# A change to a kernel

A Trainium2 kernel in raw Bass. Each change is traced through the code before it is run; then its result is given, and at the end why.

## The inputs

From the reference program:

~~~python
kernel_name = 'mk_hybrid_d2_jaxref_r8_3f3c28'
~~~

The reference program's inputs, by name, type and shape:

~~~text
L0_attn_a_x: float32 [4, 1024, 128]
L0_attn_a_W_in: float32 [128, 128]
L0_attn_a_b_in: float32 [128]
L0_attn_a_log_A: float32 [16, 8]
L0_attn_a_B_p: float32 [16, 8]
L0_attn_a_C_p: float32 [16, 8]
L0_attn_a_W_out: float32 [128, 128]
L0_attn_a_b_out: float32 [128]
L0_attn_a_gamma: float32 [128]
L0_attn_a_beta: float32 [128]
L0_attn_b_Wq: float32 [128, 128]
L0_attn_b_bq: float32 [128]
L0_attn_b_Wk: float32 [128, 128]
L0_attn_b_bk: float32 [128]
L0_attn_b_Wv: float32 [128, 128]
L0_attn_b_bv: float32 [128]
L0_ffn_gate: float32 [128, 8]
L0_ffn_experts_w1: float32 [8, 128, 512]
L0_ffn_experts_w2: float32 [8, 512, 128]
L0_ffn_experts_w3: float32 [8, 128, 512]
L1_attn_a_Wq: float32 [128, 128]
L1_attn_a_bq: float32 [128]
L1_attn_a_Wk: float32 [128, 128]
L1_attn_a_bk: float32 [128]
L1_attn_a_Wv: float32 [128, 128]
L1_attn_a_bv: float32 [128]
L1_attn_a_Wp: float32 [128, 128]
L1_attn_a_bp: float32 [128]
L1_attn_a_rel_bias_table: float32 [32, 16]
L1_attn_b_w_qkv: float32 [128, 3072]
L1_attn_b_w_out: float32 [1024, 128]
L1_attn_b_ln_g: float32 [128]
L1_attn_b_ln_b: float32 [128]
L1_attn_b_mem_beta: float32 [1, 16, 1, 1]
L1_ffn_w_router: float32 [128, 4]
L1_ffn_w_v: float32 [4, 128, 1024]
L1_ffn_w_proj: float32 [4, 512, 128]
~~~

## The kernel

This version passes the check below. Parts that the changes do not touch are left out, as marked.

~~~python
from contextlib import ExitStack
import concourse.bass as bass
from concourse import mybir
F32 = mybir.dt.float32
U32 = mybir.dt.uint32
I32 = mybir.dt.int32
ALU = mybir.AluOpType
ACT = mybir.ActivationFunctionType
AX_X = mybir.AxisListType.X
P = 128
BATCH, SEQ = 4, 1024
NT = BATCH * SEQ // P
CT = 4
CHUNK = CT * P
# ... lines 15 to 19 left out
    def sb(self, name, shape, dt=F32):
        return self.ctx.enter_context(self.nc.sbuf_tensor(f"{self.prefix}_{name}", shape, dt))
    def ps(self, name, shape, dt=F32):
# ... lines 23 to 45 left out
def bl(ap, n):
    return ap.unsqueeze(2).to_broadcast([ap.shape[0], ap.shape[1], n])
# ... lines 48 to 73 left out
        last = nc.vector.bn_stats(raw[:, k, :], tile_of(g.X, c * CT + k))
    ch.link(last)
    for k in range(CT):
        last = nc.vector.bn_aggr(g.mv4[:, k, :], raw[:, k, :])
    ch.link(last)
    return nc.vector.tensor_copy(g.MV[:, bass.ds(c * CT, CT), :], g.mv4[:])
def ssm_layer(nc, g, x, w_in_t, b_in, log_a, b_p, c_p, w_out_t, b_out, gamma, beta):
    with ExitStack() as ctx:
# ... lines 82 to 101 left out
        made, params_turned, params_ready, e_ready, setup = (s.sem(n) for n in ("made", "params_turned", "params_ready", "e_ready", "setup"))
# ... lines 103 to 110 left out
        with nc.Block() as block:
# ... lines 112 to 123 left out
            def _(pool):
                nc.gpsimd.memset(g.ident[:], 0.0).then_inc(made, 1)
# ... lines 126 to 142 left out
            def _(act):
# ... lines 144 to 163 left out
                def copy_turned(c):
# ... lines 165 to 167 left out
                    nc.scalar.activation(xt[:, c % 2, :], ps_t[c % 2][:], ACT.Copy).then_inc(xt_ready, 1)
# ... lines 169 to 211 left out
            def _(pe):
# ... lines 213 to 229 left out
                def output(c):
                    pe.wait_ge(y_ready, c + 1)
                    for k in range(CT):
                        last = nc.tensor.matmul(ps_o[c % 2][:, k, :], y[:, c % 2, k * P:k * P + P], woc[:], start=False, stop=True,
                                                skip_group_check=True)
# ... lines 235 to 237 left out
                nc.tensor.transpose(ps_o[1][:, 0, 0:4], params[:], g.ident[0:4, 0:4]).then_inc(params_turned, 1)
# ... lines 239 to 256 left out
            def _(dve):
# ... lines 258 to 272 left out
                def constants():
# ... lines 274 to 281 left out
                    nc.vector.tensor_copy(decay[:], cols[:, 4:5].to_broadcast([P, CHUNK])).then_inc(setup, 1)
                    dve.wait_ge(setup, 5)
                def scan(c):
# ... lines 285 to 289 left out
                    first = 0.0 if c % 2 == 0 else y[:, 0, CHUNK - 1:CHUNK]
                    nc.vector.tensor_tensor_scan(y[:, c % 2, :], decay[:], bh[:, c % 2, :], first, ALU.mult, ALU.add).then_inc(y_ready, 1)
# ... lines 292 to 351 left out
def expert_layer(nc, g, name, experts, top, weights, gate_w, up_of, down, result=None):
# ... lines 353 to 356 left out
    SLOTS = K + E - 1
# ... lines 358 to 362 left out
    with ExitStack() as ctx:
# ... lines 364 to 371 left out
        first = s.sb("first", [P, NT])
# ... lines 373 to 379 left out
        tiles, done, start = s.sb("tiles", [P, E]), s.sb("done", [P, E]), s.sb("start", [P, E])
# ... lines 381 to 388 left out
        sums, codes = s.sb("sums", [P, top, SLOTS]), s.sb("codes", [P, top, SLOTS])
        held, past_mid, tok, second, spare = (s.sb(n, [P, SLOTS]) for n in ("held", "past_mid", "tok", "second", "spare"))
# ... lines 391 to 401 left out
        ps = s.ps("ps", [P, 8, 512])
# ... lines 403 to 409 left out
        S = {n: s.sem(n) for n in names}
# ... lines 411 to 422 left out
        with nc.Block() as block:
            @block.sync
            def _(sp):
# ... lines 426 to 435 left out
                if result is not None:
                    for c in range(NC_):
                        if pool_adds(c):
                            sp.wait_ge(S["x_ready"], c + 1 if top == 2 else c // 2 + 1)
# ... lines 440 to 444 left out
            def _(pool):
# ... lines 446 to 469 left out
                pool.sem_inc(S["made"], 1)
# ... lines 471 to 488 left out
                for c in range(NC_):
                    if pool_adds(c):
# ... lines 491 to 500 left out
                        nc.gpsimd.tensor_tensor(xc, xc, got[:, top - 1, c * CT:c * CT + CT, :], ALU.add).then_inc(S["x_ready"], 1)
            @block.scalar
            def _(act):
# ... lines 504 to 506 left out
                nc.scalar.activation(gate_wide[:, 0:E], gate_w[:], ACT.Copy).then_inc(S["gate_ready"], 1)
                def logits_copied(b):
                    act.wait_ge(S["lg_ready"], 4 * b + 4)
                    nc.scalar.activation(turned_lg[:, b, :], ps[:, 4 + b, :], ACT.Copy).then_inc(S["lg_copied"], 1)
                for c in range(NC_):
# ... lines 512 to 514 left out
                    nc.scalar.activation(xt[:, c % 4, :], ps[:, c % 4, :], ACT.Copy).then_inc(S["xt_ready"], 1)
# ... lines 516 to 519 left out
                nc.scalar.activation(later_bf[:], later[:], ACT.Copy).then_inc(S["later_ready"], 1)
# ... lines 521 to 528 left out
                def turned_rows(n):
                    act.wait_ge(S["x_turned"], n + 1)
                    nc.scalar.activation(xst[:, n % 2, :], ps[:, 4, 0:P], ACT.Copy).then_inc(S["xst_ready"], 1)
# ... lines 532 to 536 left out
                def up_weights(n):
                    e = nc.values_load(table_e[0:1, n:n + 1], engines=(mybir.EngineType.Activation,), min_val=0, max_val=E - 1,
                                       skip_runtime_bounds_check_because="table_e counts the experts that end before a slot and is cut at E - 1 by VectorE")
                    if n >= WS:
                        act.wait_ge(S["u_ready"], n - WS + 1)
                    nc.scalar.activation(up_w[:, n % WS, :], up_of(e), ACT.Copy).then_inc(S["up_copied"], 1)
# ... lines 543 to 560 left out
            def _(pe):
# ... lines 562 to 604 left out
                def turn_rows(n):
# ... lines 606 to 608 left out
                    nc.tensor.transpose(ps[:, 4, 0:P], xs[:, n % XS, :], g.ident[:]).then_inc(S["x_turned"], 1)
# ... lines 610 to 627 left out
                for n in range(SLOTS):
# ... lines 629 to 635 left out
                    up(n, CHUNK, 2 + n % 2).then_inc(S["u_ready"], 1)
# ... lines 637 to 644 left out
            def _(dve):
# ... lines 646 to 712 left out
                nc.vector.tensor_copy(token_at[:], tok[:]).then_inc(S["table_ready"], 1)
# ... lines 714 to 717 left out
                nc.vector.tensor_tensor(result_at[:], tok[:], spare[:], ALU.add).then_inc(S["place_ready"], 1)
# ... lines 719 to 723 left out
                def hidden(n):
                    dve.wait_ge(S["silu_ready"], n + 1)
                    dve.wait_ge(S["u_ready"], n + 1)
# ... lines 727 to 750 left out
                def measure(c):
                    if pool_adds(c):
                        dve.wait_ge(S["x_ready"], c + 1 if top == 2 else c // 2 + 1)
# ... lines 754 to 768 left out
def landmark_layer(nc, g, wq, bq, wk, bk, wv, bv):
# ... lines 770 to 775 left out
    with ExitStack() as ctx:
# ... lines 777 to 783 left out
        nmx, sums, rs = s.sb("nmx", [P, NT, 2]), s.sb("sums", [P, NT, 2]), s.sb("rs", [P, NT, 2])
# ... lines 785 to 792 left out
        loaded, made, spread = (s.sem(n) for n in ("loaded", "made", "spread"))
# ... lines 794 to 802 left out
        with nc.Block() as block:
# ... lines 804 to 834 left out
            def _(act):
                nc.scalar.activation(std[:], g.MV[:, :, 1], ACT.Sqrt, bias=g.eps[:, 0:1]).then_inc(std_ready, 1)
                def copy_xt(c):
                    act.wait_ge(turned, c + 1)
                    nc.scalar.activation(xt[:, c // 2 % 2, c % 2, :], ps_o[:].rearrange("p a b -> p (a b)"), ACT.Copy).then_inc(xt_ready, 1)
# ... lines 840 to 846 left out
                def copy_eqt(k):
# ... lines 848 to 851 left out
                    nc.scalar.activation(eqt[:, b % 2, h * CT:h * CT + CT, :], ps_t[:], ACT.Copy).then_inc(eqt_ready, 1)
# ... lines 853 to 864 left out
            def _(pe):
# ... lines 866 to 879 left out
                def sum_tile(n):
# ... lines 881 to 892 left out
                    nc.tensor.transpose(ps_t[:, n % CT, :], eq[:, n % 4, :], g.ident[:]).then_inc(summed, 1)
# ... lines 894 to 915 left out
                nc.tensor.matmul(ps_sum[:, 1, 0:3 * P], g.ones[0:1, :], brow[:].rearrange("p a b -> p (a b)"), start=True, stop=True).then_inc(spread, 1)
# ... lines 917 to 943 left out
            def _(dve):
# ... lines 945 to 947 left out
                for c in range(AHEAD):
# ... lines 949 to 952 left out
                    if c == 0:
                        dve.wait_ge(spread, 1)
                        nc.vector.tensor_copy(bias[:], ps_sum[:, 1, 0:3 * P]).then_inc(spread, 1)
                dve.wait_ge(spread, 2)
# ... lines 957 to 1017 left out
def causal_layer(nc, g, wq, bq, wk, bk, wv, bv, wp, bp, table, wq_sw, bq_sw, wk_sw, bk_sw, rope, onehot):
    H, D = 16, 8
# ... lines 1020 to 1135 left out
    with ExitStack() as ctx:
# ... lines 1137 to 1157 left out
        pt = s.sb("pt", [P, 8, CHUNK])
        ysb, yrs = s.sb("ysb", [P, 2, CHUNK]), s.sb("yrs", [P, TB, G4])
        yy = s.sb("yy", [P, TB, P])
        oT = s.sb("oT", [P, SEQ])[:]
# ... lines 1162 to 1167 left out
        ps = s.ps("ps", [P, 8, 512])
# ... lines 1169 to 1187 left out
        st_ready, bias_added, p_ready, pv_done = (s.sem(n) for n in ("st_ready", "bias_added", "p_ready", "pv_done"))
# ... lines 1189 to 1200 left out
        with nc.Block() as block:
            @block.sync
            def _(sp):
# ... lines 1204 to 1223 left out
                def stack(u):
# ... lines 1225 to 1229 left out
                    heads = slice(gr * G4, gr * G4 + G4)
                    q_rows = dram_pieces[0][b % 2].rearrange("a d h t -> (a d) h t")[:, heads]
                    k_rows = dram_pieces[1][b % 2].rearrange("d c h t -> (d c) h t")[:, heads]
                    sp.dma_start(stacks[0:KD, u % 3, 0], q_rows.unsqueeze(1).to_broadcast([NP * D, NP, G4, SEQ])).then_inc(stacks_loaded[u % 3], 16)
                    for a in range(NP):
                        sp.dma_start(stacks[a * NP * D:(a + 1) * NP * D, u % 3, 1], k_rows).then_inc(stacks_loaded[u % 3], 16)
# ... lines 1236 to 1244 left out
                sp.dma_start(dram_toeplitz, bass.AP(dram_bias.tensor, P - 1, [[384, H], [-1, P], [1, W2]])).then_inc(toeplitz_stored, 16)
# ... lines 1246 to 1248 left out
            def _(pool):
# ... lines 1250 to 1257 left out
                nc.gpsimd.memset(vp[:, :, :, :, D:D + 1], 1.0).then_inc(filled, 1)
# ... lines 1259 to 1292 left out
            def _(act):
                nc.scalar.activation(norm_std[:], g.MV[:, :, 1], ACT.Sqrt, bias=g.eps[:, 0:1]).then_inc(std_ready, 1)
                def turn_bias(gr, n):
                    heads = slice(gr * G4 // 2, gr * G4 // 2 + G4 // 2)
                    turned = slot_row(n).rearrange("p (h r w) -> p r h w", r=2, w=W2)
                    act.wait_ge(slot_filled, n + 1)
                    nc.scalar.activation(bias_kp[:, 0, heads], turned[:, 0], ACT.Copy).then_inc(bias_copied, 1)
                    nc.scalar.activation(bias_kd[:, heads], turned[:, 1], ACT.Copy).then_inc(bias_copied, 1)
                    act.wait_ge(bias_rest1, gr + 1)
                    nc.scalar.activation(bias_kp[:, 1, heads], bias_rest[:, gr], ACT.Copy).then_inc(bias2, 1)
                def turn_x(b, n):
                    act.wait_ge(slot_filled, n + 1)
                    nc.scalar.activation(xt[:], slot_row(n), ACT.Copy).then_inc(xt_ready, 1)
                    act.wait_ge(xt_ready, b + 1)
                    act.sem_inc(slot_free[n % 2], 1)
                def split(b, side, part):
# ... lines 1309 to 1312 left out
                    for h, cols in enumerate(halves_of(b)):
                        if part == 0:
                            act.wait_ge(full_ready, projected(b, side, (h + 1) * len(parts_of(b)) // len(halves_of(b)) - 1))
                            nc.scalar.activation(piece[:, 0, cols], full[:, cols], ACT.Copy).then_inc(piece1, 1)
                        if part == 2:
                            act.wait_ge(rest1, pieces_made(b, side, h))
                            nc.scalar.activation(piece[:, 1, cols], full[:, cols], ACT.Copy).then_inc(piece2, 1)
                def values(b, n):
                    act.wait_ge(slot_filled, n + 1)
                    nc.scalar.activation(vp[:, b % 2, :, :, 0:D], slot(n).rearrange("p a (t h d) -> p (a t) h d", t=CT, d=D), ACT.Copy).then_inc(vp_ready, 1)
                    act.wait_ge(vp_ready, b + 1)
                    act.sem_inc(slot_free[n % 2], 1)
                def scores(u, bi, j0):
                    lo, mid, hi = span(*blocks[bi])
                    c0 = blocks[bi][0] * CHUNK
                    for j in range(j0, j0 + 2):
# ... lines 1329 to 1337 left out
                        nc.scalar.activation(pt[:, i % 8, lo - c0:hi - c0], ps[:, tile_bank(i), lo - c0:hi - c0], ACT.Exp, scale=SCALE).then_inc(p_ready, 1)
                def copy_y(u, bi):
# ... lines 1340 to 1343 left out
                    nc.scalar.activation(ysb[:, k % 2, :], ps[:, 7, :], ACT.Copy).then_inc(y_copied, 1)
                def turn_y(b, n):
                    act.wait_ge(slot_filled, n + 1)
                    nc.scalar.activation(oT, slot_row(n), ACT.Copy).then_inc(oT_ready, 1)
# ... lines 1348 to 1351 left out
            def _(pe):
# ... lines 1353 to 1356 left out
                nc.tensor.transpose(ps[:, S0, 0:5], brows[:], g.ident[0:5, 0:5]).then_inc(brows_turned, 1)
                pe.wait_ge(table_loaded, 16 * 2)
                pe.wait_ge(filled, 2)
                nc.tensor.matmul(ps[0:H, 0, 0:384], table_sb[:, :], pick_sb, start=True, stop=True).then_inc(slot_filled, 1)
# ... lines 1361 to 1405 left out
                def lower(u, n):
                    pe.wait_ge(m_ready, u + 1)
                    claim(n)
                    nc.tensor.transpose(slot_row(n)[0:ROWS, 0:P], m_all[:], g.ident[:]).then_inc(slot_filled, 1)
                def scores(u, bi, j0):
# ... lines 1411 to 1419 left out
                    for j in range(j0, j0 + 2):
                        i = u * NS + bi * G4 + j
                        if i >= NSB:
                            pe.wait_ge(p_ready, i - NSB + 1)
# ... lines 1424 to 1430 left out
                def products(u, bi):
# ... lines 1432 to 1440 left out
                    for j in range(G4):
                        i = u * NS + bi * G4 + j
                        pe.wait_ge(p_ready, i + 1)
                        nc.tensor.matmul(ps[32 * j:32 * j + D + 1, 7, lo - c0:hi - c0], vp[:, b % 2, kt, gr * G4 + j, :], pt[:, i % 8, lo - c0:hi - c0],
                                         start=(kt == 0), stop=(kt == 4 * q4 + 3), skip_group_check=True).then_inc(pv_done, 1)
                def gather_y(u, n):
                    pe.wait_ge(y_copied, 2 * u + 2)
                    claim(n)
                    for k in range(TB):
                        last = nc.tensor.transpose(slot_row(n)[:, k * P:k * P + P], ysb[:, k // CT, k % CT * P:k % CT * P + P], g.ident[:])
                    last.then_inc(slot_filled, 1)
                def turn_y(b, n):
                    pe.wait_ge(yy_ready, (b + 1) * NG)
                    claim(n)
                    for k in range(TB):
                        last = nc.tensor.transpose(slot_row(n)[:, k * P:k * P + P], yy[:, k, :], g.ident[:])
                    last.then_inc(slot_filled, 1)
                def out(b, n):
                    pe.wait_ge(oT_ready, b + 1)
                    claim(n)
                    for h in range(2):
                        for k in range(CT):
                            last = nc.tensor.matmul(slot(n)[:, h, k * P:k * P + P], oT[:, h * CHUNK + k * P:h * CHUNK + k * P + P], w[:, 5, :],
# ... lines 1464 to 1468 left out
            def _(dve):
                ch = Chain(dve, chain)
                nc.vector.tensor_copy(ident_bf[:], g.ident[:]).then_inc(ident_ready, 1)
# ... lines 1472 to 1474 left out
                def turn_x(b, n):
                    if b == 0:
# ... lines 1477 to 1480 left out
                        nc.vector.tensor_copy(bias_rows, ps[0:H, 0, 0:384]).then_inc(bias_made, 1)
# ... lines 1482 to 1486 left out
                        nc.vector.tensor_copy(bv_wide[:], bv_col.to_broadcast([P, P])).then_inc(bv_spread, 1)
# ... lines 1488 to 1521 left out
                def turn_bias(gr, n):
                    heads = slice(gr * G4 // 2, gr * G4 // 2 + G4 // 2)
                    turned = slot_row(n).rearrange("p (h r w) -> p r h w", r=2, w=W2)
                    dve.wait_ge(bias_copied, 2 * gr + 2)
                    nc.vector.tensor_tensor(bias_rest[:, gr], turned[:, 0], bias_kp[:, 0, heads], ALU.subtract).then_inc(bias_rest1, 1)
# ... lines 1527 to 1529 left out
                    nc.vector.tensor_tensor(bias_kp[:, 2, heads], bias_rest[:, gr], bias_kp[:, 1, heads], ALU.subtract).then_inc(bias_split, 1)
# ... lines 1531 to 1571 left out
                def gather_y(u, n):
# ... lines 1573 to 1577 left out
                    ch.link(nc.vector.reciprocal(yrs[:], turned[:, :, :, D]))
                    nc.vector.tensor_tensor(yy[:, :, gr * G4 * D:gr * G4 * D + G4 * D].rearrange("p t (j d) -> p t j d", d=D),
                                            turned[:, :, :, 0:D], yrs[:].unsqueeze(3).to_broadcast([P, TB, G4, D]), ALU.mult).then_inc(yy_ready, 1)
                    dve.wait_ge(yy_ready, u + 1)
                    dve.sem_inc(slot_free[n % 2], 1)
                def out(b, n):
# ... lines 1584 to 1589 left out
                    if b == BATCH - 1:
# ... lines 1591 to 1600 left out
def memory_layer(nc, g, wq, wk, wv, w_out, ln_g, ln_b, mem_beta, rope):
    H, D, SEG = 16, 64, 32
    W = SEQ // SEG
    QH = 4
    NQ = H // QH
    PB = QH // 2
    SCALE = D ** -0.5
    E1 = D + 1
    PR, NU, SC = 0, PB * E1, 2 * PB * E1
    UP, OT = 4, 192
    N = W * NQ
    LEARNED = N - NQ
    GROUP = 4 * NQ
    with ExitStack() as ctx:
        s = Scope(nc, ctx, "im")
        norm = Norm(nc, g, s)
        w2 = s.sb("w2", [P, 2, H // 2, P])
        wv_s = s.sb("wv", [P, H * D])
        wo = s.sb("wo", [P, H // 2, P])
        lncol = s.sb("lncol", [P, 2])
        cs = s.sb("cs", [P, 2, SEG])
        mask = s.sb("mask", [P, PB, SEG])
        gate = s.sb("gate", [P, 3, H])
        xn = s.sb("xn2", [P, 2, CT, P])
        XT = s.sb("xt_all", [P, W, BATCH * SEG])
        ee, rr, below = s.sb("ee", [P, 4 * P]), s.sb("rr", [P, 4 * P]), s.sb("below", [P, 4 * P])
        t1, t2, mates = s.sb("t1", [P, 4 * P]), s.sb("t2", [P, 2, 4 * P]), s.sb("mates", [P, 2, 4 * P])
        rope_qk = s.sb("rope_qk", [P, 2, 2 * PB, P])
        el = s.sb("el", [P, 3, 2 * PB, P])
        mem = s.sb("mem", [P, NQ, BATCH, PB, E1])
        lift = s.sb("lift", [P, NQ, 2, QH * D])
        uu = s.sb("uu", [P, 2, QH, E1])
# ... lines 1633 to 1640 stand in the diff
        raw = s.sb("raw", [P, BATCH, 6])
        ps = s.ps("ps", [P, 8, 512])
        b_qk, b_lift = ps[:, 2, :], ps[:, 3, :]
        b_up = ps[:, UP:UP + BATCH, 0:PB * E1]
        b_ot = ps[:, UP:UP + PB, OT:OT + P]
# ... lines 1646 to 1652 stand in the diff
        def both_banks(first, width):
            return ps[:, 0:2, first:first + width]
        def pairs(ap):
            return ap.rearrange("p (e k) d -> p e k d", e=2)
        def over(ap, n):
            return ap.rearrange("p (e k) -> p e k", e=2).unsqueeze(3).to_broadcast([P, 2, PB, n])
        def sorted_heads(ap):
            return ap.rearrange("p (k e) d -> p e k d", e=2)
        prev_view, num_view = (both_banks(c, PB * E1).rearrange("p e (k d) -> p e k d", k=PB) for c in (PR, NU))
        score_view = both_banks(SC, PB * SEG)
        def values_of(j):
            return lift[:, j % NQ, 0].rearrange("p (h d) -> p h d", h=QH)
        parts = [(i, PB * q) for i in range(W // 4) for q in range(NQ)]
        products, added_in, stats_in = {}, {}, {}
        for p, (i, first) in enumerate(parts):
            for b in range(BATCH):
                slot = GROUP * (i + 1) + 4 + (2 * first + b) // (1 if i < W // 4 - 2 else 2)
                if i == W // 4 - 1:
                    slot = N + 1 + first // PB
                products.setdefault(slot, []).append((p, b))
            added_in[slot + 1] = p
            if p % NQ == NQ - 1 and i < W // 4 - 1:
                for b in range(BATCH):
                    stats_in[slot + 2 + b] = (i, b)
        adds_by = [sum(at <= k for at in added_in) for k in range(N + 7)]
        def idle(*_):
            pass
        with nc.Block() as block:
            @block.sync
            def _(sp):
# ... lines 1683 to 1690 left out
                for k in range(N):
# ... lines 1692 to 1697 left out
            def _(pool):
                nc.gpsimd.memset(mask[:], 0.0).then_inc(S["made"], 1)
                for b in range(BATCH):
                    pool.wait_ge(S["made"], b + 1)
                    nc.gpsimd.affine_select(out=mask[32 * b:32 * b + 32], in_=mask[32 * b:32 * b + 32], compare_op=ALU.is_ge, fill=-1.0e30,
                                            base=0, pattern=[[0, PB], [-1, SEG]], channel_multiplier=1).then_inc(S["made"], 1)
                pool.wait_ge(S["made"], 5)
                nc.gpsimd.memset(mem[:], 0.0).then_inc(S["made"], 1)
                pool.wait_ge(S["made"], 6)
                nc.gpsimd.memset(mem[:, :, :, :, D:E1], 1.0e-6).then_inc(S["made"], 1)
# ... lines 1708 to 1732 stand in the diff
                    new = pairs(uu[:, j % 2, :, 0:D])
                    nc.gpsimd.tensor_tensor(new, new, sorted_heads(values_of(j)), ALU.subtract).then_inc(S["u_ready"], 1)
                def rotate(k):
                    if k >= 2:
                        pool.wait_ge(S["scored"], k - 1)
# ... lines 1738 to 1741 left out
                    pool.wait_ge(S["below_exp"], k + 1)
                    if k >= 3:
                        pool.wait_ge(S["recalled"], k - 2)
                    nc.gpsimd.tensor_tensor(el[:, k % 3].rearrange("p a b -> p (a b)"), ee[:], rr[:], ALU.add).then_inc(S["el_ready"], 1)
                for k in range(N + 3):
# ... lines 1747 to 1753 stand in the diff
                        rotate(k)
            @block.scalar
            def _(act):
                norm.act_std(act)
                act.wait_ge(S["rows_loaded"], 32)
                for c in range(2 * BATCH):
                    b, h = c // 2, c % 2
                    act.wait_ge(S["turned"], c + 1)
                    nc.scalar.activation(XT[:, h * 16:h * 16 + 16, b * SEG:b * SEG + SEG], ps[:, 2 + c % 2, :].rearrange("p (w t) -> p w t", t=SEG), ACT.Identity,
                                         scale=lncol[:, 0:1], bias=lncol[:, 1:2]).then_inc(S["xt_ready"], 1)
                act.wait_ge(S["gate_loaded"], 16)
                nc.scalar.activation(gate[:, 1, :], gate[:, 0, :], ACT.Exp, scale=-1.0)
                nc.scalar.activation(gate[:, 2, :], gate[:, 0, :], ACT.Exp).then_inc(S["g_ready"], 1)
                def copy_out(j):
                    act.wait_ge(S["weighed"], j + 1)
                    w, q = j // NQ, j % NQ
                    if j >= 2 * GROUP and j % GROUP == 0:
                        act.wait_ge(S["out_ready"], 4 * NQ * (j // GROUP - 1))
                    nc.scalar.activation(oT[:, w // 4 % 2, q * PB:q * PB + PB, :, w % 4, :], b_ot.rearrange("p n (b t) -> p n b t", t=SEG), ACT.Copy).then_inc(S["ot_copied"], 1)
                def features(k):
                    act.wait_ge(S["proj_ready"], k + 1)
                    if k:
                        act.wait_ge(S["el_ready"], k)
                    nc.scalar.activation(below[:], b_qk, ACT.Relu, scale=-1.0).then_inc(S["below_ready"], 1)
                    nc.scalar.activation(rr[:], b_qk, ACT.Relu).then_inc(S["er_ready"], 1)
                    act.wait_ge(S["below_ready"], k + 1)
                    nc.scalar.activation(ee[:], below[:], ACT.Exp, scale=-1.0).then_inc(S["below_exp"], 1)
                def recall(j):
                    act.wait_ge(S["nm_ready"], j + 1)
                    if j:
                        act.wait_ge(S["pn_ready"], j)
                    for h in range(QH):
                        last = nc.scalar.activation(pe_[:, h, :], s1[:, h, :], ACT.Exp, bias=nm[:, h:h + 1], accum_out=sm[:, j % 2, h:h + 1])
                    last.then_inc(S["p_ready"], 1)
                def lift_out(k):
                    act.wait_ge(S["lift_ready"], k + 1)
                    if k >= NQ:
                        act.wait_ge(S["weighed"], k - NQ + 1)
                    nc.scalar.activation(lift[:, k % NQ].rearrange("p a b -> p (a b)"), b_lift, ACT.Copy).then_inc(S["lifted"], 1)
                for k in range(-1, N + 5):
                    if 0 <= k - 4 < N:
                        copy_out(k - 4)
                    if 0 <= k < N:
                        lift_out(k)
                    if k + 1 < N:
                        features(k + 1)
                    if 0 <= k - 2 < N:
                        recall(k - 2)
            @block.tensor
            def _(pe):
                def for_heads(fn):
                    for blk in range(PB):
                        for b in range(BATCH):
                            for parity in range(2):
                                last = fn(slice(D * parity, D * parity + D), parity, blk, b, slice(SEG * b, SEG * b + SEG))
                    return last
                def score(j):
                    r = j % 2
                    pe.wait_ge(S["rope_ready"], j + 1)
                    if j:
                        pe.wait_ge(S["m1_ready"], j)
                    for_heads(lambda half, bank, blk, b, tok: nc.tensor.matmul(ps[tok, bank, SC + blk * SEG:SC + blk * SEG + SEG], rope_qk[half, r, blk, tok], rope_qk[half, r, PB + blk, tok],
                                                                               start=True, stop=True, skip_group_check=True)).then_inc(S["scored"], 1)
                def weigh(j):
                    pe.wait_ge(S["m1_ready"], j + 1)
                    if LEARNED:
# ... lines 1820 to 1832 stand in the diff
                    if j >= NQ:
                        pe.wait_ge(S["mem_ready"], j - NQ + 1)
                    for_heads(lambda half, bank, blk, b, tok: nc.tensor.matmul(ps[tok, bank, PR + blk * E1:PR + blk * E1 + E1], el[half, r, PB + blk, tok], mem[half, q, b, blk, :],
                                                                               start=True, stop=True, skip_group_check=True))
                def num(j):
                    q, r = j % NQ, j % 3
                    for_heads(lambda half, bank, blk, b, tok: nc.tensor.matmul(ps[tok, bank, NU + blk * E1:NU + blk * E1 + E1], el[half, r, blk, tok], mem[half, q, b, blk, :],
                                                                               start=True, stop=True, skip_group_check=True)).then_inc(S["recalled"], 1)
                def lift_values(k):
                    q = k % NQ
                    if k:
                        pe.wait_ge(S["lifted"], k)
                    nc.tensor.matmul(b_lift[:, 0:QH * D], XT[:, k // NQ, :], wv_s[:, q * QH * D:(q + 1) * QH * D], start=True, stop=True)
                def project(k):
                    q = k % NQ
# ... lines 1848 to 1850 left out
                    x = XT[:, k // NQ, :]
                    for i in range(2):
                        for n in range(PB):
                            c = (i * PB + n) * P
                            last = nc.tensor.matmul(b_qk[:, c:c + P], w2[:, i, q * PB + n, :], x, start=True, stop=True)
                    last.then_inc(S["proj_ready"], 1)
                def product(k, p, b):
                    i, first = parts[p]
                    pe.wait_ge(S["ot_copied"], GROUP * i + 3 * NQ + first // PB + 1)
                    pe.wait_ge(S["mem_ready"], min(k - 3, LEARNED))
                    if p:
                        pe.wait_ge(S["x_ready"], p)
                    for f in range(first, first + PB):
                        last = nc.tensor.matmul(b_out[:, b // 2, b % 2, :], oT[:, i % 2, f, b].rearrange("p s t -> p (s t)"), wo[:, f, :], start=(f == first), stop=(f == first + PB - 1))
                    last.then_inc(S["out_ready"], 1)
                def learn(j):
                    r = j % 2
                    pe.wait_ge(S["u_ready"], j + 1)
                    pe.wait_ge(S["lifted"], j + 1)
                    if j:
                        pe.wait_ge(S["mem_ready"], j)
                        pe.wait_ge(S["ot_copied"], j)
                    if adds_by[j + 3]:
                        pe.wait_ge(S["x_ready"], adds_by[j + 3])
                    keys = lift[:, j % NQ, 1].rearrange("p (n f) -> p n f", f=P)
                    for blk in range(PB):
                        for parity in range(2):
                            half = slice(D * parity, D * parity + D)
                            for b in range(BATCH):
                                tok = slice(SEG * b, SEG * b + SEG)
                                last = nc.tensor.matmul(b_up[half, b, blk * E1:blk * E1 + E1], keys[tok, blk, half], uu[tok, r, PB * parity + blk, :],
                                                        start=True, stop=True, skip_group_check=True)
                    last.then_inc(S["upd_ready"], 1)
                def lift_keys(k):
                    pe.wait_ge(S["el_ready"], k + 1)
# ... lines 1886 to 1892 stand in the diff
                        pe.wait_ge(S["xt_ready"], c - 1)
                    for n in range(CT):
                        last = nc.tensor.transpose(ps[:, 2 + c % 2, n * P:n * P + P], xn[:, c % 2, n, :], g.ident[:])
                    last.then_inc(S["turned"], 1)
                pe.wait_ge(S["xt_ready"], 2 * BATCH)
                pe.wait_ge(S["loaded"], 80)
                for k in range(-1, N + 5):
                    if 0 <= k - 2 < N:
                        score(k - 2)
                        prev(k - 2)
                    if 0 <= k < N:
                        lift_values(k)
                    if 0 <= k - 4 < N:
                        weigh(k - 4)
                    if 0 <= k - 2 < N:
                        num(k - 2)
                    if 0 <= k < N:
                        lift_keys(k)
                    if k + 1 < N:
# ... lines 1912 to 1917 left out
            def _(dve):
                norm.dve_rstd(dve)
                for c in range(2 * BATCH):
                    if c >= 2:
                        dve.wait_ge(S["turned"], c - 1)
                    for n in range(CT):
                        t = c * CT + n
# ... lines 1925 to 1931 stand in the diff
                dve.wait_ge(S["loaded"], 80)
                seg = lambda ap: ap.rearrange("p (n t) -> p n t", t=SEG)
                tab = lambda i: bc(cs[:, i, :], 4 * P // SEG)
                def remember(j):
                    dve.wait_ge(S["upd_ready"], j + 1)
                    m = mem[:, j % NQ].rearrange("p b k e -> p b (k e)")
# ... lines 1938 to 1947 left out
                def shares(j):
                    dve.wait_ge(S["p_ready"], j + 1)
                    nc.vector.reciprocal(rs[:], sm[:, j % 2]).then_inc(S["rsum_ready"], 1)
                def scale_p(j):
                    dve.wait_ge(S["rsum_ready"], j + 1)
                    nc.vector.tensor_tensor(pn[:], pe_[:], bl(rs[:], SEG), ALU.mult).then_inc(S["pn_ready"], 1)
# ... lines 1954 to 1960 stand in the diff
                    dve.wait_ge(S["recalled"], j + 1)
                    nc.vector.scalar_tensor_tensor(s1[:].rearrange("p (e k) t -> p e (k t)", e=2), score_view, SCALE, bc(mask[:].rearrange("p k t -> p (k t)"), 2),
                                                   ALU.mult, ALU.add).then_inc(S["s1_ready"], 1)
                    nc.vector.reciprocal(rd[:].rearrange("p (e k) -> p e k", e=2), prev_view[:, :, :, D]).then_inc(S["rd_ready"], 1)
                    dve.wait_ge(S["s1_ready"], j + 1)
                    nc.vector.tensor_reduce(nm[:], s1[:], AX_X, ALU.max, negate=True).then_inc(S["nm_ready"], 1)
                    dve.wait_ge(S["rd_ready"], j + 1)
                    nc.vector.scalar_tensor_tensor(dn[:].rearrange("p (e k) -> p e k", e=2), num_view[:, :, :, D], 1.0e-6,
                                                   gate[:, 1, q * QH:q * QH + QH].rearrange("p (k e) -> p e k", e=2), ALU.add, ALU.mult).then_inc(S["den_ready"], 1)
                    if 2 <= j < LEARNED:
                        dve.wait_ge(S["upd_ready"], j - 1)
                    nc.vector.tensor_tensor(pairs(uu[:, r, :, 0:D]), prev_view[:, :, :, 0:D], over(rd[:], D), ALU.mult).then_inc(S["known"], 1)
                    dve.wait_ge(S["den_ready"], j + 1)
                    nc.vector.reciprocal(dn[:], dn[:]).then_inc(S["dn_ready"], 1)
                    dve.wait_ge(S["dn_ready"], j + 1)
                    if j >= 2:
                        dve.wait_ge(S["weighed"], j - 1)
                    nc.vector.tensor_tensor(sorted_heads(m1[:, r]), num_view[:, :, :, 0:D], over(dn[:], D), ALU.mult).then_inc(S["m1_ready"], 1)
                def add(p):
                    tile = parts[p][0]
                    dve.wait_ge(S["out_ready"], BATCH * (p + 1))
                    if p:
                        dve.wait_ge(S["x_ready"], p)
                    rows = g.X[:, tile:NT:SEQ // P, :].rearrange("p (c d) f -> p c d f", c=2)
                    nc.vector.tensor_tensor(rows, rows, b_out, ALU.add).then_inc(S["x_ready"], 1)
                def row_stats(i, b):
                    dve.wait_ge(S["x_ready"], NQ * (i + 1))
                    nc.vector.bn_stats(raw[:, b, :], g.X[:, i + b * (SEQ // P), :]).then_inc(S["stats"], 1)
                def row_sums(i, b):
                    dve.wait_ge(S["stats"], BATCH * i + b + 1)
                    nc.vector.bn_aggr(g.MV[:, i + b * (SEQ // P), :], raw[:, b, :])
                for k in range(N + 6):
                    if 0 <= k - 4 < LEARNED:
                        remember(k - 4)
                    if k < N:
                        sines(k)
                    if k < N:
                        cosines(k)
                    if 0 <= k - 3 < N:
                        shares(k - 3)
                    if 0 <= k - 3 < N:
                        scale_p(k - 3)
                        turn_p(k - 3)
                    if k in added_in:
                        add(added_in[k])
                    if k - 1 in stats_in:
                        row_sums(*stats_in[k - 1])
                    if k in stats_in:
                        row_stats(*stats_in[k])
                    if 0 <= k - 2 < N:
                        recall(k - 2)
                for b in range(BATCH):
                    row_stats(W // 4 - 1, b)
                for b in range(BATCH):
# ... lines 2015 to 2018 left out
def build(nc, a, out):
    with ExitStack() as ctx:
# ... lines 2021 to 2024 left out
        g.ident, g.ones = s.sb("ident", [P, P]), s.sb("ones", [P, P])
        g.eps, g.iota8 = s.sb("eps", [P, 1]), s.sb("iota8", [P, 8])
        g.stored = s.sem("stored")
        E0, E1 = a["L0_ffn_gate"].shape[1], a["L1_ffn_w_router"].shape[1]
# ... lines 2029 to 2055 left out
        layers = [
            lambda: ssm_layer(nc, g, *(a["L0_attn_a_" + n] for n in ("x", "W_in", "b_in", "log_A", "B_p", "C_p", "W_out", "b_out", "gamma", "beta"))),
# ... lines 2058 to 2071 left out
def shape_constants():
    import math
    import numpy as np
    T, D = 1024, 8
    inv = (1.0 / 10000.0 ** (np.arange(0, D, 2, dtype=np.float32) / D)).astype(np.float32)
# ... lines 2077 to 2098 left out
def kernel(**inputs):
# ... lines 2100 to 2106 left out
    for name in ("Wq", "bq", "Wk", "bk"):
        m = _np.asarray(inputs["L1_attn_a_" + name])
        laid["L1_attn_a_" + name + "_swapped"] = m.reshape(m.shape[:-1] + (16, 2, 4))[..., ::-1, :].reshape(m.shape)
# ... lines 2110 to 2116 left out
    for name in laid:
        arr = _np.ascontiguousarray(laid[name])
        arrays[f"in_{name}_dram"] = arr
        aps[name] = nc.dram_tensor(f"in_{name}_dram", arr.shape, _mybir.dt.from_np(arr.dtype), kind="ExternalInput").ap()
# ... lines 2121 to 2124 left out
~~~

## The check

Each version is built for the chip and then run in the instruction-level simulator with its race detector on. The run must end, and the outputs must be finite and agree with the reference within bounds. A version can fail by a data race, a semaphore race, a deadlock, NaN or inf, wrong values, a read of memory that it has not written, or a refusal by the build. The simulator fills memory that was never written with NaN and refuses most reads of bytes that still belong to an earlier tile.

## Change 1, to the kernel above

~~~diff
--- before.py
+++ after.py
@@ -1633,8 +1633,8 @@
         rd, dn = s.sb("rd", [P, QH]), s.sb("dn", [P, QH])
         s1 = s.sb("s1", [P, QH, SEG])
         pe_, pn, pt = s.sb("pe_", [P, QH, SEG]), s.sb("pn", [P, QH, SEG]), s.sb("pt", [P, QH, SEG])
-        pt_e = s.sb("pt_e", [P, 2, QH, BATCH, SEG])
-        own, share, own_g = s.sb("own", [P, BATCH, SEG]), s.sb("share", [P, H]), s.sb("own_g", [P, NQ, QH, BATCH, SEG])
+        pt_g = s.sb("pt_g", [P, 2, QH, SEG])
+        share, sorted_share = s.sb("share", [P, H]), s.sb("sorted_share", [P, NQ, QH])
         nm, sm, rs = s.sb("nm", [P, QH]), s.sb("sm", [P, 2, QH]), s.sb("rs", [P, QH])
         m1 = s.sb("m1", [P, 2, QH, D])
         oT = s.sb("ot", [P, 2, H // 2, BATCH, 4, SEG])
@@ -1646,7 +1646,7 @@
         b_out = ps[:, UP + 2:UP + 4, OT:OT + 2 * P].rearrange("p c (d f) -> p c d f", f=P)
         names = ("rows_loaded", "gate_loaded", "loaded", "made", "g_ready", "setup", "xn_ready", "turned", "xt_ready", "proj_ready", "t2_ready", "mates_even", "mates_odd",
                  "ab_used", "below_ready", "er_ready", "below_exp", "el_ready", "rope_ready", "lift_ready", "lifted", "scored", "recalled", "s1_ready", "rd_ready", "nm_ready",
-                 "known", "u_ready", "den_ready", "dn_ready", "m1_ready", "p_ready", "share_ready", "own_gated", "rsum_ready", "pn_ready", "pt_ready", "pte_ready",
+                 "known", "u_ready", "den_ready", "dn_ready", "m1_ready", "p_ready", "share_ready", "share_sorted", "rsum_ready", "pn_ready", "pt_ready", "ptg_ready",
                  "upd_ready", "mem_ready", "weighed", "ot_copied", "out_ready", "x_ready", "stats")
         S = {n: s.sem(n) for n in names}
         mates_ready = (S["mates_even"], S["mates_odd"])
@@ -1708,25 +1708,16 @@
                 pool.wait_ge(S["made"], 7)
                 nc.gpsimd.memset(uu[:, :, :, D:E1], -1.0).then_inc(S["made"], 1)
                 pool.wait_ge(S["made"], 8)
-                nc.gpsimd.memset(own[:], 0.0).then_inc(S["made"], 1)
-                for b in range(BATCH):
-                    pool.wait_ge(S["made"], 9 + b)
-                    nc.gpsimd.memset(own[SEG * b:SEG * b + SEG, b, :], 1.0).then_inc(S["made"], 1)
-                pool.wait_ge(S["made"], 13)
                 pool.wait_ge(S["share_ready"], 1)
                 for q in range(NQ):
-                    for e in range(2):
-                        shape = [P, PB, BATCH, SEG]
-                        gated = nc.gpsimd.tensor_tensor(own_g[:, q, e * PB:e * PB + PB], own[:].unsqueeze(1).to_broadcast(shape),
-                                                        share[:, q * QH + e:q * QH + QH:2].unsqueeze(2).unsqueeze(3).to_broadcast(shape), ALU.mult)
-                gated.then_inc(S["own_gated"], 1)
-                pool.wait_ge(S["own_gated"], 1)
-                def spread(j):
+                    gated = nc.gpsimd.tensor_copy(sorted_share[:, q].rearrange("p (e k) -> p k e", e=2), share[:, q * QH:q * QH + QH].rearrange("p (k e) -> p k e", e=2))
+                gated.then_inc(S["share_sorted"], 1)
+                pool.wait_ge(S["share_sorted"], 1)
+                def gate_p(j):
                     pool.wait_ge(S["pt_ready"], j + 1)
                     if j >= 2:
                         pool.wait_ge(S["weighed"], j - 1)
-                    shape = [P, QH, BATCH, SEG]
-                    nc.gpsimd.tensor_tensor(pt_e[:, j % 2], pt[:].unsqueeze(2).to_broadcast(shape), own_g[:, j % NQ], ALU.mult).then_inc(S["pte_ready"], 1)
+                    nc.gpsimd.tensor_tensor(pt_g[:, j % 2], pt[:], bl(sorted_share[:, j % NQ], SEG), ALU.mult).then_inc(S["ptg_ready"], 1)
                 def surprise(j):
                     pool.wait_ge(S["known"], j + 1)
                     pool.wait_ge(S["lifted"], j + 1)
@@ -1747,7 +1738,7 @@
                     if k < N:
                         features(k)
                     if 0 <= k - 3 < N:
-                        spread(k - 3)
+                        gate_p(k - 3)
                     if 0 <= k - 3 < LEARNED:
                         surprise(k - 3)
                     if k < N:
@@ -1820,13 +1811,15 @@
                         pe.wait_ge(S["mem_ready"], min(j + 1, LEARNED))
                     if j:
                         pe.wait_ge(S["ot_copied"], j)
-                    pe.wait_ge(S["pte_ready"], j + 1)
+                    pe.wait_ge(S["ptg_ready"], j + 1)
                     for n in range(PB):
                         nc.tensor.matmul(ps[:, UP + n, OT:OT + P], m1[:, j % 2, 2 * n:2 * n + 2, :].rearrange("p h d -> p (h d)"), g.ident[:], start=True, stop=False, skip_group_check=True)
                     for n in range(PB):
-                        for e in range(2):
-                            last = nc.tensor.matmul(ps[D * e:D * e + D, UP + n, OT:OT + P], values_of(j)[:, 2 * n + e, :], pt_e[:, j % 2, PB * e + n].rearrange("p b t -> p (b t)"),
-                                                    start=False, stop=True, skip_group_check=True)
+                        for b in range(BATCH):
+                            tok = slice(SEG * b, SEG * b + SEG)
+                            for e in range(2):
+                                last = nc.tensor.matmul(ps[D * e:D * e + D, UP + n, OT + SEG * b:OT + SEG * b + SEG], values_of(j)[tok, 2 * n + e, :], pt_g[tok, j % 2, PB * e + n, :],
+                                                        start=False, stop=True, skip_group_check=True)
                     last.then_inc(S["weighed"], 1)
                 def prev(j):
                     q, r = j % NQ, j % 3
@@ -1886,7 +1879,7 @@
                     for n in range(PB):
                         last = nc.tensor.transpose(b_lift[:, QH * D + n * P:QH * D + n * P + P], el[:, k % 3, PB + n, :], g.ident[:])
                     last.then_inc(S["lift_ready"], 1)
-                pe.wait_ge(S["made"], 13)
+                pe.wait_ge(S["made"], 8)
                 for c in range(2 * BATCH):
                     pe.wait_ge(S["xn_ready"], c + 1)
                     if c >= 2:
@@ -1925,7 +1918,7 @@
                         last = nc.vector.tensor_scalar(xn[:, c % 2, n, :], g.X[:, t, :], g.MV[:, t, 0:1], norm.RS[:, t:t + 1], ALU.subtract, ALU.mult)
                     last.then_inc(S["xn_ready"], 1)
                 dve.wait_ge(S["g_ready"], 1)
-                dve.wait_ge(S["made"], 13)
+                dve.wait_ge(S["made"], 8)
                 nc.vector.tensor_scalar_add(gate[:, 1:3, :], gate[:, 1:3, :], 1.0).then_inc(S["setup"], 1)
                 dve.wait_ge(S["setup"], 1)
                 nc.vector.reciprocal(share[:], gate[:, 2, :]).then_inc(S["share_ready"], 1)
@@ -1954,7 +1947,7 @@
                 def turn_p(j):
                     dve.wait_ge(S["pn_ready"], j + 1)
                     if j:
-                        dve.wait_ge(S["pte_ready"], j)
+                        dve.wait_ge(S["ptg_ready"], j)
                     nc.vector.transpose(pt[:].rearrange("p a b -> p (a b)"), pn[:].rearrange("p a b -> p (a b)")).then_inc(S["pt_ready"], 1)
                 def recall(j):
                     q, r = j % NQ, j % 2
~~~

### Trace

1. The hunks in order.
- Buffers: `pt_e` [P,2,4,4,32], `own` and `own_g` go. `pt_g` [P,2,4,32] and `sorted_share` [P,NQ,QH] come.
- Names: `own_gated` becomes `share_sorted`, and `pte_ready` becomes `ptg_ready`.
- Pool setup: five memsets with `made` increments and their waits go. Four `tensor_copy` into `sorted_share` replace eight multiplies. `spread` becomes `gate_p`.
- Pool loop: the call is renamed.
- PE `weigh`: the wait is renamed. Each K=128, N=128 product becomes four K=32, N=32 products over `tok`, into banks UP+n = 4 and 5, columns OT+32b.
- PE and VectorE: `made` 13 becomes 8.
- VectorE `turn_p`: the wait is renamed.

2. Space. `pt_e` was 2·4·4·32·4 = 4096 bytes a partition, `own` 512, and `own_g` 4·4·4·32·4 = 8192. The new tiles take 1024 and 64 bytes. The footprint shrinks, so space is no risk.

3. Does `made` still reach 8? The mask memset gives 1, four `affine_select` give 5, `mem` gives 6, the 1.0e-6 columns give 7, and the `uu` memset gives 8. Pool itself waits for 8. PE and VectorE waiting for 8 see every surviving producer done. The removed increments 9 to 13 belonged only to `own`, which has no reader left in the printed lines. Waits inside left-out lines are not judged.

4. Is `sorted_share` right? The destination `"p (e k) -> p k e"` puts position 2e+k at (k,e). The source `"p (k e) -> p k e"` puts head 2k+e there. So `sorted_share[q, 2e+k] = share[4q+2k+e]`. The removed code put `share[:, q*QH+e : q*QH+QH : 2]` at e*PB+k, the same mapping. `share` is written by VectorE's reciprocal with `share_ready`, and Pool waits for it first.

5. Do four copies with one increment leave a gap on Pool? The cores are not ordered against each other, but each core owns 16 partitions. `gate_p` reads `sorted_share` on the same partitions that the core wrote. The last copy increments `share_sorted`, and `pool.wait_ge(S["share_sorted"], 1)` follows; every core handles its partitions of the four copies in turn, so completion of the last on all cores covers the earlier ones.

6. `gate_p` shapes: `pt` is [P,4,32], `bl(sorted_share[:, q], 32)` is [P,4,32], and `pt_g[:, j%2]` is [P,4,32]. All are fp32 in SBUF, which Pool may use. At j=0 it waits `pt_ready` 1. At j=2 it waits `weighed` 1, so slot 0 is no longer read by weigh(0). At j=N-1 it waits `weighed` N-2. VectorE's `turn_p(j)` waits `ptg_ready` ≥ j before it overwrites `pt`. These close both write-after-read cases.

7. Can the order deadlock? weigh(0) waits `ptg_ready` 1. That needs `pt_ready` 1, from turn_p(0) at VectorE k=3, and gate_p(0) at Pool k=3. weigh(0) is issued at PE k=4. Nothing in that chain waits for weigh(0), and the renamed semaphore has the same counts as before. No cycle arises.

8. Values. `pn` holds [(b,t), h, s]. VectorE transposes 32×32 blocks, so `pt` holds [(b,s), h, t]. The old `own` made the off-batch blocks zero, so output column (b,t) summed only rows 32b..32b+31. The new product takes `values_of(j)[tok, 2n+e, :]` [32,64] as stationary and `pt_g[tok, j%2, 2e+n, :]` [32,32] as moving, into OT+32b..OT+32b+31. This is the same sum without the zero terms.

9. Accumulation bits. The identity product with `start=True` writes partitions 0–127, columns OT..OT+127 of bank UP+n, so it sets all bits there. The later ones use `start=False` and add. No start comes between, as both identity products precede them and sit in different banks. Columns OT+32b end at 192+127 = 319, within 512. The bookkeeping is sound if the writes land singly.

10. Are the operands legal? K=32 starts at rows 0, 32, 64 and 96; the output starts at partition 0 or 64 with M=64. `learn` already issues `keys[tok, blk, half]` with K=32 rows and a 64-partition output, so the row and column positions match the operand starts.

11. Does splitting K place different row tiles in one PSUM bank? Take j=0, n=0. b=0,e=0 uses rows 0–31 and writes bank 4, partitions 0–63. b=0,e=1 uses rows 0–31 and writes bank 4, partitions 64–127. b=1,e=0 uses rows 32–63 and writes bank 4, partitions 0–63 again. b=2 and b=3 follow from rows 64–95 and 96–127 into the same bank and the same quadrants.

12. Are those ordered? The Trainium skill's PSUM page says different row tiles cannot access one bank at the same time and that software must synchronise them; two such writes into one bank × quadrant raise the collision error, or give silently wrong sums at very small widths. Its TensorE page has matmuls on distinct row groups running concurrently, started about 4 ns apart. Completion in program order does not prevent the overlap. Disjoint columns (OT against OT+32) do not help, because the hazard is by bank and quadrant. Between b=0,e=0 and b=1,e=0 stands a single matmul of 32 columns and no wait. The only increment is the one on the last product.

13. Do the surrounding kernels avoid this? `learn` also uses four row tiles, but writes `b_up[half, b, ...]`, bank UP+b, a separate bank for each batch. `score`, `prev` and `num` use row halves 0–63 and 64–127 and write `ps[tok, bank, ...]` with bank equal to parity. Each row tile has its own bank there. The removed `weigh` used all 128 rows, a single row tile, so it could share bank UP+n. The new `weigh` is the only printed place in this layer where row tiles meet in a bank with no wait between them.

14. The remaining neighbours. `copy_out(j)` on ScalarE waits `weighed` j+1, on the last product; matmuls complete in order, so the read is covered. `pe.wait_ge(S["ot_copied"], j)` still guards the overwrite. No cross-engine fault appears.

15. Weighing. Arithmetic, counts, shapes and slot reuse hold. The fault is in `weigh`: from j=0, unsynchronised matmuls from row groups 0, 32, 64 and 96 write the same quadrants of bank 4, and then of bank 5. This occurs on every trip. The forecast is a PSUM bank conflict reported as a race at the first `weigh`. What remains uncertain is whether the check sees two writes of one engine as conflicting; if not, the values come out right.

Verdict before the run: it fails with a data race (chance of passing: 32 in 100).

### Result

The version failed with a data race.

~~~text
PsumBankConflict: PSUM bank conflict (core 0): PE WRITE(im_ps) and the earlier PE WRITE(im_ps) both use PSUM bank 4, partitions 0-31, and nothing orders them: the earlier instruction is PE instruction #6617 and engine PE is only synchronized with PE instructions through #6581. PSUM collision: two Tensor Engine matmuls from different row tiles (stationary operands at SBUF partitions 0 and 32, tiling mode 32x64) write the same PSUM bank quadrant (partitions 0-63 and 0-63) without ordering. The PE array runs different row tiles of one tiling mode concurrently; on trn2 this is NRT error 1004 (PSUM_COLLISION) at 4 or more fp32 columns per matmul and silently wrong sums at 1-2 columns.
Prior Instruction I-34528 :  PE Matmult out=[dt.float32@im_ps_set+2240:[[4096, 64], [1, 32]]] in=[dt.float32@im_pt_g_set:[[256, 32], [1, 32]], dt.float32@im_lift_set:[[2048, 32], [1, 64]]] start_tensor_calc=False stop_tensor_calc=True tile_size=(32, 64) tile_position=(0, 0) 
Current Instruction I-34530 :  PE Matmult out=[dt.float32@im_ps_set+2272:[[4096, 64], [1, 32]]] in=[dt.float32@im_pt_g_set+8192:[[256, 32], [1, 32]], dt.float32@im_lift_set+65536:[[2048, 32], [1, 64]]] start_tensor_calc=False stop_tensor_calc=True tile_size=(32, 64) tile_position=(32, 0) 
~~~

## Trying a fix

Steps 11 and 12 found it: out offsets 2240 and 2272 are bank 4, columns 192 and 224, the b=0 and b=1 products from SBUF partitions 0 and 32. A repair must complete each row tile before the next; splitting banks would instead disturb `b_ot`.

~~~diff
--- before.py
+++ after.py
@@ -1648,5 +1648,5 @@
                  "ab_used", "below_ready", "er_ready", "below_exp", "el_ready", "rope_ready", "lift_ready", "lifted", "scored", "recalled", "s1_ready", "rd_ready", "nm_ready",
                  "known", "u_ready", "den_ready", "dn_ready", "m1_ready", "p_ready", "share_ready", "share_sorted", "rsum_ready", "pn_ready", "pt_ready", "ptg_ready",
-                 "upd_ready", "mem_ready", "weighed", "ot_copied", "out_ready", "x_ready", "stats")
+                 "upd_ready", "mem_ready", "weighed", "rows_weighed", "ot_copied", "out_ready", "x_ready", "stats")
         S = {n: s.sem(n) for n in names}
         mates_ready = (S["mates_even"], S["mates_odd"])
@@ -1815,10 +1815,13 @@
                     for n in range(PB):
                         nc.tensor.matmul(ps[:, UP + n, OT:OT + P], m1[:, j % 2, 2 * n:2 * n + 2, :].rearrange("p h d -> p (h d)"), g.ident[:], start=True, stop=False, skip_group_check=True)
-                    for n in range(PB):
-                        for b in range(BATCH):
-                            tok = slice(SEG * b, SEG * b + SEG)
+                    for b in range(BATCH):
+                        tok = slice(SEG * b, SEG * b + SEG)
+                        for n in range(PB):
                             for e in range(2):
                                 last = nc.tensor.matmul(ps[D * e:D * e + D, UP + n, OT + SEG * b:OT + SEG * b + SEG], values_of(j)[tok, 2 * n + e, :], pt_g[tok, j % 2, PB * e + n, :],
                                                         start=False, stop=True, skip_group_check=True)
+                        if b < BATCH - 1:
+                            last.then_inc(S["rows_weighed"], 1)
+                            pe.wait_ge(S["rows_weighed"], (BATCH - 1) * j + b + 1)
                     last.then_inc(S["weighed"], 1)
                 def prev(j):
~~~

Batch is now the outer loop, so one row tile fills both banks and completes before the next begins. Each `weigh` adds three increments, matched by waits up to 3j+3; PE waits only for its own issued products. `learn` shares banks 4 and 5, but `ot_copied` and `mem_ready` order it against `weigh`. One more semaphore and the final values are the remaining risks, both small. Chance of passing: 90 in 100.

The patched version passed the check.

The pass confirms that waiting on `rows_weighed` after batches 0 to 2 cures the fault and hides no second one; the patched version was not run on a chip. It gives up overlap between row tiles. "A repair must complete each row tile before the next" is too strong: a bank per row tile, as in `learn`, would also serve. The forecast's `mem_ready` ordering rests on left-out lines of `remember`. No other printed place needs mending.

## Why change 1 failed

The deciding rule is in the Trainium skill's PSUM page: different row tiles may not write one bank quadrant at the same time, even at disjoint columns, and software has to order them. Before the change, each value product in `weigh` read all 128 rows, so there was one row tile and queue order was enough.

A chip would be harmed: these products have 32 columns, and the page measured error 1004 at 4 or more.

The trace in hindsight. The forecast was right. Steps 11 and 12 decided it: the first lists the rows and bank of each batch, the second applies the row-tile rule to exactly the pair that was reported. Step 13 rightly contrasted `learn`, where each row tile has its own bank. The doubt in step 15, whether two writes of one engine count as a conflict, is settled: the checker reports them. The value argument of steps 8 and 9 was not reached in the failing run; the patched version keeps the same products and its outputs agree with the reference.

To carry over. When a full-K matmul is split into products over slices of its rows, check that no two row tiles of one tiling mode write the same PSUM bank and quadrant without a wait for the earlier one's completion or an explicit drain between them, because disjoint columns and in-order completion do not protect a shared bank quadrant.
